# Moving one more embedding table from row gather to one-hot selection, and regularising the gather, transpose and dot schedule around it

A Trainium2 kernel in raw Bass, reviewed for correctness before it was run.

## The reference

~~~python
import numpy as np
import jax
import jax.numpy as jnp
def _softmax(x, axis=-1):
    return jax.nn.softmax(x, axis=axis)
def _gelu(x):
    return jax.nn.gelu(x, approximate=True)
def _silu(x):
    return jax.nn.silu(x)
def _sigmoid(x):
    return jax.nn.sigmoid(x)
def _layernorm(x, axis=-1, eps=1e-05):
    m = jnp.mean(x, axis=axis, keepdims=True)
    v = jnp.var(x, axis=axis, keepdims=True)
    return (x - m) / jnp.sqrt(v + eps)
def _scatter_add(tgt, idx, src, axis=0):
    return tgt.at[idx].add(src)
def _segment_sum(src, seg, n):
    return jax.ops.segment_sum(src, seg, n)
kernel_name = 'mk_dlrm_tower_d1_rec_r8_de08eb'
def setup_inputs(seed: int=0):
    np.random.seed(seed)
    _w = jnp.asarray
    def _rec_inputs():
        import jax
        import jax.numpy as jnp
        _tk = jax.random.key(seed)
        dense_ctx = jax.random.normal(jax.random.fold_in(_tk, 190), (512, 16), jnp.float32)
        ids = jnp.stack([jax.random.randint(jax.random.fold_in(_tk, 200 + f), (512,), 0, v, jnp.int32) for f, v in enumerate([1000, 1250, 1250, 125000, 12500, 1000, 12500, 12500, 12500, 12500, 1250, 1000, 1000, 1000, 1250, 12500, 1250, 1250, 1250, 12500, 12500, 1000, 1000, 1000, 1250, 1250, 1000, 1000, 1000, 1250, 1250, 1250])], axis=1)
        tbl_0 = 0.05 * jax.random.normal(jax.random.fold_in(_tk, 500 + 0), (1000, 128), jnp.float32)
        tbl_1 = 0.05 * jax.random.normal(jax.random.fold_in(_tk, 500 + 1), (1250, 128), jnp.float32)
        tbl_2 = 0.05 * jax.random.normal(jax.random.fold_in(_tk, 500 + 2), (1250, 128), jnp.float32)
        tbl_3 = 0.05 * jax.random.normal(jax.random.fold_in(_tk, 500 + 3), (125000, 128), jnp.float32)
        tbl_4 = 0.05 * jax.random.normal(jax.random.fold_in(_tk, 500 + 4), (12500, 128), jnp.float32)
        tbl_5 = 0.05 * jax.random.normal(jax.random.fold_in(_tk, 500 + 5), (1000, 128), jnp.float32)
        tbl_6 = 0.05 * jax.random.normal(jax.random.fold_in(_tk, 500 + 6), (12500, 128), jnp.float32)
        tbl_7 = 0.05 * jax.random.normal(jax.random.fold_in(_tk, 500 + 7), (12500, 128), jnp.float32)
        tbl_8 = 0.05 * jax.random.normal(jax.random.fold_in(_tk, 500 + 8), (12500, 128), jnp.float32)
        tbl_9 = 0.05 * jax.random.normal(jax.random.fold_in(_tk, 500 + 9), (12500, 128), jnp.float32)
        tbl_10 = 0.05 * jax.random.normal(jax.random.fold_in(_tk, 500 + 10), (1250, 128), jnp.float32)
        tbl_11 = 0.05 * jax.random.normal(jax.random.fold_in(_tk, 500 + 11), (1000, 128), jnp.float32)
        tbl_12 = 0.05 * jax.random.normal(jax.random.fold_in(_tk, 500 + 12), (1000, 128), jnp.float32)
        tbl_13 = 0.05 * jax.random.normal(jax.random.fold_in(_tk, 500 + 13), (1000, 128), jnp.float32)
        tbl_14 = 0.05 * jax.random.normal(jax.random.fold_in(_tk, 500 + 14), (1250, 128), jnp.float32)
        tbl_15 = 0.05 * jax.random.normal(jax.random.fold_in(_tk, 500 + 15), (12500, 128), jnp.float32)
        tbl_16 = 0.05 * jax.random.normal(jax.random.fold_in(_tk, 500 + 16), (1250, 128), jnp.float32)
        tbl_17 = 0.05 * jax.random.normal(jax.random.fold_in(_tk, 500 + 17), (1250, 128), jnp.float32)
        tbl_18 = 0.05 * jax.random.normal(jax.random.fold_in(_tk, 500 + 18), (1250, 128), jnp.float32)
        tbl_19 = 0.05 * jax.random.normal(jax.random.fold_in(_tk, 500 + 19), (12500, 128), jnp.float32)
        tbl_20 = 0.05 * jax.random.normal(jax.random.fold_in(_tk, 500 + 20), (12500, 128), jnp.float32)
        tbl_21 = 0.05 * jax.random.normal(jax.random.fold_in(_tk, 500 + 21), (1000, 128), jnp.float32)
        tbl_22 = 0.05 * jax.random.normal(jax.random.fold_in(_tk, 500 + 22), (1000, 128), jnp.float32)
        tbl_23 = 0.05 * jax.random.normal(jax.random.fold_in(_tk, 500 + 23), (1000, 128), jnp.float32)
        tbl_24 = 0.05 * jax.random.normal(jax.random.fold_in(_tk, 500 + 24), (1250, 128), jnp.float32)
        tbl_25 = 0.05 * jax.random.normal(jax.random.fold_in(_tk, 500 + 25), (1250, 128), jnp.float32)
        tbl_26 = 0.05 * jax.random.normal(jax.random.fold_in(_tk, 500 + 26), (1000, 128), jnp.float32)
        tbl_27 = 0.05 * jax.random.normal(jax.random.fold_in(_tk, 500 + 27), (1000, 128), jnp.float32)
        tbl_28 = 0.05 * jax.random.normal(jax.random.fold_in(_tk, 500 + 28), (1000, 128), jnp.float32)
        tbl_29 = 0.05 * jax.random.normal(jax.random.fold_in(_tk, 500 + 29), (1250, 128), jnp.float32)
        tbl_30 = 0.05 * jax.random.normal(jax.random.fold_in(_tk, 500 + 30), (1250, 128), jnp.float32)
        tbl_31 = 0.05 * jax.random.normal(jax.random.fold_in(_tk, 500 + 31), (1250, 128), jnp.float32)
        _rk = jax.random.fold_in(_tk, 7)
        W_top1 = 0.0441942 * jax.random.normal(jax.random.fold_in(_tk, 801), (512, 512), jnp.float32)
        W_top2 = 0.0441942 * jax.random.normal(jax.random.fold_in(_tk, 802), (512, 256), jnp.float32)
        W_top3 = 0.0625 * jax.random.normal(jax.random.fold_in(_tk, 803), (256, 1), jnp.float32)
        b_top1 = jnp.zeros((512,), jnp.float32)
        b_top2 = jnp.zeros((256,), jnp.float32)
        return (dense_ctx, ids, tbl_0, tbl_1, tbl_2, tbl_3, tbl_4, tbl_5, tbl_6, tbl_7, tbl_8, tbl_9, tbl_10, tbl_11, tbl_12, tbl_13, tbl_14, tbl_15, tbl_16, tbl_17, tbl_18, tbl_19, tbl_20, tbl_21, tbl_22, tbl_23, tbl_24, tbl_25, tbl_26, tbl_27, tbl_28, tbl_29, tbl_30, tbl_31, W_top1, b_top1, W_top2, b_top2, W_top3)
    dense_ctx, ids, tbl_0, tbl_1, tbl_2, tbl_3, tbl_4, tbl_5, tbl_6, tbl_7, tbl_8, tbl_9, tbl_10, tbl_11, tbl_12, tbl_13, tbl_14, tbl_15, tbl_16, tbl_17, tbl_18, tbl_19, tbl_20, tbl_21, tbl_22, tbl_23, tbl_24, tbl_25, tbl_26, tbl_27, tbl_28, tbl_29, tbl_30, tbl_31, W_top1, b_top1, W_top2, b_top2, W_top3 = _rec_inputs()
    def _L0_rec_setup():
        import jax, jax.numpy as jnp
        import numpy as np
        N_FEATS = 32
        EMBED_D = 128
        BATCH = 2048
        SELF_INTERACTION = False
        key = jax.random.key(seed)
        x = jax.random.normal(key, (BATCH, N_FEATS, EMBED_D), dtype=jnp.float32)
        return {'x': x}
    _L0_rec_all = _L0_rec_setup()
    _L0_rec_in = {k: v for k, v in _L0_rec_all.items() if k in ()}
    del _L0_rec_all
    return {'dense_ctx': dense_ctx, 'ids': ids, 'tbl_0': tbl_0, 'tbl_1': tbl_1, 'tbl_2': tbl_2, 'tbl_3': tbl_3, 'tbl_4': tbl_4, 'tbl_5': tbl_5, 'tbl_6': tbl_6, 'tbl_7': tbl_7, 'tbl_8': tbl_8, 'tbl_9': tbl_9, 'tbl_10': tbl_10, 'tbl_11': tbl_11, 'tbl_12': tbl_12, 'tbl_13': tbl_13, 'tbl_14': tbl_14, 'tbl_15': tbl_15, 'tbl_16': tbl_16, 'tbl_17': tbl_17, 'tbl_18': tbl_18, 'tbl_19': tbl_19, 'tbl_20': tbl_20, 'tbl_21': tbl_21, 'tbl_22': tbl_22, 'tbl_23': tbl_23, 'tbl_24': tbl_24, 'tbl_25': tbl_25, 'tbl_26': tbl_26, 'tbl_27': tbl_27, 'tbl_28': tbl_28, 'tbl_29': tbl_29, 'tbl_30': tbl_30, 'tbl_31': tbl_31, 'W_top1': W_top1, 'b_top1': b_top1, 'W_top2': W_top2, 'b_top2': b_top2, 'W_top3': W_top3}
def reference(dense_ctx, ids, tbl_0, tbl_1, tbl_2, tbl_3, tbl_4, tbl_5, tbl_6, tbl_7, tbl_8, tbl_9, tbl_10, tbl_11, tbl_12, tbl_13, tbl_14, tbl_15, tbl_16, tbl_17, tbl_18, tbl_19, tbl_20, tbl_21, tbl_22, tbl_23, tbl_24, tbl_25, tbl_26, tbl_27, tbl_28, tbl_29, tbl_30, tbl_31, W_top1, b_top1, W_top2, b_top2, W_top3):
    import jax
    import jax.numpy as jnp
    def _L0_rec_ref(x):
        import jax, jax.numpy as jnp
        import numpy as np
        N_FEATS = 32
        EMBED_D = 128
        BATCH = 2048
        SELF_INTERACTION = False
        B, N, D = x.shape
        dot = jnp.einsum('bnd,bmd->bnm', x, x)
        k = 0 if SELF_INTERACTION else 1
        iu, ju = jnp.triu_indices(N, k=k)
        flat = dot[:, iu, ju]
        return flat
    e = jnp.stack([tbl_0[ids[:, 0]], tbl_1[ids[:, 1]], tbl_2[ids[:, 2]], tbl_3[ids[:, 3]], tbl_4[ids[:, 4]], tbl_5[ids[:, 5]], tbl_6[ids[:, 6]], tbl_7[ids[:, 7]], tbl_8[ids[:, 8]], tbl_9[ids[:, 9]], tbl_10[ids[:, 10]], tbl_11[ids[:, 11]], tbl_12[ids[:, 12]], tbl_13[ids[:, 13]], tbl_14[ids[:, 14]], tbl_15[ids[:, 15]], tbl_16[ids[:, 16]], tbl_17[ids[:, 17]], tbl_18[ids[:, 18]], tbl_19[ids[:, 19]], tbl_20[ids[:, 20]], tbl_21[ids[:, 21]], tbl_22[ids[:, 22]], tbl_23[ids[:, 23]], tbl_24[ids[:, 24]], tbl_25[ids[:, 25]], tbl_26[ids[:, 26]], tbl_27[ids[:, 27]], tbl_28[ids[:, 28]], tbl_29[ids[:, 29]], tbl_30[ids[:, 30]], tbl_31[ids[:, 31]]], axis=1)
    z = _L0_rec_ref(e)
    z = z.reshape(z.shape[0], -1)
    h = jnp.concatenate([z, dense_ctx], axis=1)
    h = jnp.maximum(h @ W_top1 + b_top1, 0.0)
    h = jnp.maximum(h @ W_top2 + b_top2, 0.0)
    y = h @ W_top3
    return y
_drawn_inputs = setup_inputs
def setup_inputs(seed=0):
    import zlib
    import numpy as np
    out = dict(_drawn_inputs(seed))
    spreads = {'b_top1': (0.0, 0.1), 'b_top2': (0.0, 0.1)}
    factors = {}
    for name, (base, spread) in spreads.items():
        noise = np.random.default_rng([zlib.crc32(name.encode()), seed]).standard_normal(out[name].shape)
        drawn = base * np.exp(spread * noise) if base else spread * noise
        out[name] = jnp.asarray(drawn.astype(out[name].dtype))
    for name, factor in factors.items():
        out[name] = (out[name] * factor).astype(out[name].dtype)
    return out
~~~

## The kernel before

This version passed the check below.

~~~python
import concourse.bass as bass
from concourse import mybir
from contextlib import ExitStack
P = 128
B, F, D = 512, 32, 128
ROWS = [1000, 1250, 1250, 125000, 12500, 1000, 12500, 12500, 12500, 12500, 1250, 1000, 1000, 1000,
        1250, 12500, 1250, 1250, 1250, 12500, 12500, 1000, 1000, 1000, 1250, 1250, 1000, 1000,
        1000, 1250, 1250, 1250]
PICK = 15
PICKED = sorted(range(F), key=lambda f: (ROWS[f], f))[:PICK]
GATHERED = [f for f in range(F) if f not in PICKED]
SLOTS = GATHERED + PICKED
GF = len(GATHERED)
KR = [-(-ROWS[f] // P) for f in PICKED]
KRMAX = max(KR)
CHUNK0 = [sum(KR[:t]) for t in range(PICK + 1)]
STEPS = sorted(set(KR))
PIECE = 2
PIECES0 = KR[0] // PIECE
LOW_CUT, HOT_CUT = [4, 4, 2], [3]
def cut(k, sizes):
    at = [0]
    while at[-1] < k:
        at.append(min(k, at[-1] + sizes[min(len(at), len(sizes)) - 1]))
    return list(zip(at[:-1], at[1:]))
LOWS = [cut(KR[0], [PIECE])] + [cut(k, LOW_CUT) for k in KR[1:]]
LOW0 = [sum(len(p) for p in LOWS[:t]) for t in range(PICK + 1)]
BY_ACT = [2, 4, 5, 5, 5, 5, 5, 5, 5, 5, 5, 6, 6, 6, 6]
LEAD, AHEAD = 2, 2
TWOS = -(-PICK // 2)
ACT0 = [sum(BY_ACT[:t]) for t in range(PICK + 1)]
ACT_K0 = [KR[0] - BY_ACT[0]] + [0] * (PICK - 1)
DVE_K0 = [0] + BY_ACT[1:]
GRP, BLK = 64, 128
GROUPS, BLOCKS = B // GRP, B // BLK
TB, SUB = 4, 32
MORE = GF - 4 * TB
BANKS = 1 + BLK // SUB
NB = BLOCKS * BANKS
TILES = [TB if k % BANKS else MORE for k in range(NB)]
TILE0 = [sum(TILES[:k]) for k in range(NB + 1)]
TURNED = PICK - 1
TABLES_HELD, IDS_HELD, HOT, ROWS_HELD = 3, 4, 16, 4
NARROW = max(BY_ACT)
CTX = 16
PAIR_K = 16
PC = F * PAIR_K // P
H1, H2 = 512, 256
N1, N2 = H1 // P, H2 // P
PARTS = [(0, 2), (2, 3), (3, 4)]
def build(nc, row_ids, pick_ids, tables, lone, picked, context, w1, w2, small, y):
    f32, f32r, i32, i16 = mybir.dt.float32, mybir.dt.float32r, mybir.dt.int32, mybir.dt.int16
    ALU = mybir.AluOpType
    ACT = mybir.ActivationFunctionType
    ctx = ExitStack()
    with ctx:
        def sb(name, shape, dt):
            return ctx.enter_context(nc.sbuf_tensor(name, shape, dt))
        def pb(name):
            return ctx.enter_context(nc.psum_tensor(name, [P, B], f32))
        def sem(name):
            return ctx.enter_context(nc.semaphore(name))
        ident = sb("ident", [P, P], f32)
        id_sb = sb("id_sb", [P, 2, TILE0[NB]], i32)
        row_no = sb("row_no", [P, TILE0[NB]], i32)
        rows = sb("rows", [P, ROWS_HELD, TB, D], f32)
        emb = sb("emb", [P, B, F], f32)
        own_row_i = sb("own_row_i", [P, len(STEPS), KRMAX], i32)
        own_row = sb("own_row", [P, len(STEPS), KRMAX], f32)
        pick_id = sb("pick_id", [P, IDS_HELD, B], i16)
        home = sb("home", [P, 2, 2 * F, BLK // 4], f32)
        table = home[:, :, :, :].rearrange("p i c g -> p (i c g)")[:, 0:TABLES_HELD * KRMAX * D].rearrange(
            "p (t n) -> p t n", t=TABLES_HELD)
        high = sb("high", [P, TABLES_HELD, KRMAX * D], f32r)
        low = sb("low", [P, TABLES_HELD, KRMAX * D], f32r)
        onehot = sb("onehot", [P, HOT, B], f32r)
        narrow = sb("narrow", [P, 2, NARROW, B], mybir.dt.float16)
        dot_sb = home
        pairs = sb("pairs", [P, BLOCKS, 4, PC, BLK // 4], f32)
        w1_sb = sb("w1_sb", [P, PC, H1], f32)
        w2_sb = sb("w2_sb", [P, N1, H2], f32)
        small_sb = sb("small_sb", [P, N1 + 2 * N2], f32)
        h1 = sb("h1", [P, N1, B], f32)
        h2 = sb("h2", [P, N2, B], f32)
        y_row = sb("y_row", [1, B], f32)
        b1 = small_sb[:, 0:N1]
        b2 = small_sb[:, N1:N1 + N2]
        w3 = small_sb[:, N1 + N2:N1 + 2 * N2]
        turn_ps = [pb(f"turn_ps{i}") for i in range(2)]
        free_ps = [pb(f"free_ps{i}") for i in range(2)]
        two_ps = [ctx.enter_context(nc.psum_tensor(f"two_ps{i}", [P, 2, B], f32)) for i in range(2)]
        pick_ps = [two_ps[(TWOS - 1) % 2][:, i, :] for i in range(2)]
        dot_ps = [free_ps, [two_ps[TWOS % 2][:, i, :] for i in range(2)]]
        h1_ps = [[pick_ps[r % 2][:, BLK * n:BLK * (n + 1)] for n in range(N1)] for r in range(BLOCKS - 1)]
        h1_ps += [[bank[:, 0:BLK] for bank in (turn_ps[0], turn_ps[1], dot_ps[0][1], dot_ps[1][0])]]
        h2_ps = [[dot_ps[0][0][:, 2 * BLK * n:2 * BLK * (n + 1)] for n in range(N2)],
                 [pick_ps[1][:, BLK * n:BLK * (n + 1)] for n in range(N2)],
                 [bank[:, 0:BLK] for bank in (dot_ps[1][1], dot_ps[0][0])]]
        y_ps = [pick_ps[0][0:1, 0:2 * BLK], pick_ps[0][0:1, 2 * BLK:3 * BLK], pick_ps[1][0:1, 0:BLK]]
        last_dot_ps = [dot_ps[1][1], dot_ps[0][1]]
        LAST = BLOCKS - 1
        dot_out = [nc.dram_tensor(f"dot_out{r}", (4, F * (F + 1), BLK // 4), f32).ap() for r in range(BLOCKS)]
        row_ids_in = sem("row_ids_in")
        pick_ids_in = [sem(f"pick_ids_in{t}") for t in range(PICK)]
        piece_in = [sem(f"piece_in{j}") for j in range(PIECES0)]
        table_in = [sem(f"table_in{t}") for t in range(PICK)]
        context_in = sem("context_in")
        weights_in = sem("weights_in")
        rows_in = [sem(f"rows_in{i}") for i in range(ROWS_HELD)]
        late_rows_in = sem("late_rows_in")
        stored = sem("stored")
        ident_ready = sem("ident_ready")
        own_rows_made = sem("own_rows_made")
        own_row_ready = sem("own_row_ready")
        row_no_ready = sem("row_no_ready")
        high_ready = sem("high_ready")
        low_ready = sem("low_ready")
        onehot_dve = sem("onehot_dve")
        narrow_ready = sem("narrow_ready")
        onehot_act = sem("onehot_act")
        picked_done = sem("picked_done")
        pick_emb_ready = sem("pick_emb_ready")
        turned = sem("turned")
        emb_ready = sem("emb_ready")
        last_emb_dve = sem("last_emb_dve")
        dots = sem("dots")
        dots_act = sem("dots_act")
        dots_dve = sem("dots_dve")
        dots_stored = [sem(f"dots_stored{r}") for r in range(BLOCKS)]
        pairs_in = [sem(f"pairs_in{r}") for r in range(BLOCKS)]
        h1_done = sem("h1_done")
        h1_act = sem("h1_act")
        h1_dve = sem("h1_dve")
        h2_done = sem("h2_done")
        h2_act = sem("h2_act")
        h2_dve = sem("h2_dve")
        y_done = sem("y_done")
        y_copied = sem("y_copied")
        def width(t):
            return KR[t] * D
        def by_dve(t):
            return CHUNK0[t] - ACT0[t]
        def samples(part):
            r0, r1 = PARTS[part]
            return slice(BLK * r0, BLK * r1)
        def copy_dots(copy, grp, j):
            at = GRP // 4 * (grp % 2) + GRP // 8 * j
            return copy(dot_sb[:, grp // 2 % 2, :, at:at + GRP // 8],
                        dot_ps[grp % 2][j][:, :].rearrange("p (g c) -> p c g", c=2 * F))
        def dots_store(queue, r, s):
            queue.dma_start(dot_out[r][s, 0:F * F, :].rearrange("(a j) g -> a j g", j=F),
                            dot_sb[32 * s:32 * s + 32, r % 2, F * (s % 2):F * (s % 2) + F, :]
                            ).then_inc(dots_stored[r], 16)
        def pairs_load(queue, r, q):
            skewed = dot_out[r].rearrange("s (a x) g -> a s x g", x=F + 1)
            queue.dma_start(pairs[32 * q:32 * q + 32, r, :, :, :].rearrange("a s c g -> a s (c g)"),
                            skewed[:, :, 1 + PC * q:1 + PC * (q + 1), :].rearrange("a s c g -> a s (c g)")
                            ).then_inc(pairs_in[r], 16)
        def y_out(copy, r0, r1, sums):
            return copy(y_row[:, BLK * r0:BLK * r1].rearrange("p (r g s) -> p r s g", r=r1 - r0, s=4),
                        sums.rearrange("p (r s g) -> p r s g", r=r1 - r0, s=4))
        def copy_last_emb(copy, half):
            b0 = B - SUB + SUB // 2 * half
            return copy(emb[:, b0:b0 + SUB // 2, 0:4 * TB],
                        turn_ps[(NB - 1 + half) % 2][:, 0:2 * P].rearrange("p (b f) -> p b f", f=4 * TB))
        def copy_last_dots(copy, half):
            at = BLK // 4 - GRP // 8 + GRP // 16 * half
            return copy(dot_sb[:, LAST % 2, :, at:at + GRP // 16],
                        last_dot_ps[half][:, 0:B // 2].rearrange("p (g c) -> p c g", c=2 * F))
        block = ctx.enter_context(nc.Block())
        @block.sync
        def _(sp):
            def ids_load(t):
                if t >= IDS_HELD:
                    sp.wait_ge(onehot_dve, by_dve(t - IDS_HELD + 1))
                    sp.wait_ge(narrow_ready, ACT0[t - IDS_HELD + 1])
                sp.dma_start(pick_id[:, t % IDS_HELD, :], pick_ids[:, t, :]).then_inc(pick_ids_in[t], 16)
            def table_load(t):
                if t >= TABLES_HELD:
                    sp.wait_ge(low_ready, LOW0[t - TABLES_HELD + 1])
                sp.dma_start(table[:, t % TABLES_HELD, 0:width(t)],
                             picked[P * CHUNK0[t]:P * CHUNK0[t + 1], :].rearrange("(p k) d -> p (k d)", k=KR[t])
                             ).then_inc(table_in[t], 16)
            sp.dma_start(id_sb[:, :, :], row_ids).then_inc(row_ids_in, 16)
            first = picked[0:P * KR[0], :].rearrange("(p k) d -> p (k d)", k=KR[0])
            n = PIECE * D
            for j in range(PIECES0):
                sp.dma_start(table[:, 0, n * j:n * (j + 1)], first[:, n * j:n * (j + 1)]).then_inc(piece_in[j], 16)
            table_load(1)
            for t in range(2, PICK):
                ids_load(t)
                table_load(t)
            for r in range(BLOCKS):
                sp.dma_start(dot_out[r][:, F * F:F * F + CTX, :], context[r]).then_inc(context_in, 16)
            sp.dma_start(small_sb[:, :], small).then_inc(weights_in, 16)
            for c in (0, 2):
                sp.dma_start(w1_sb[:, c:c + 2, :], w1[:, c:c + 2, :]).then_inc(weights_in, 16)
            sp.dma_start(w2_sb[:, :, :], w2.rearrange("(c p) n -> p c n", p=P)).then_inc(weights_in, 16)
            sp.wait_ge(context_in, 16 * BLOCKS)
            def block_out(r):
                sp.wait_ge(dots_act, 2 * r + 2 + (r == LAST))
                sp.wait_ge(dots_dve, 2 * r + 2)
                for s in mine(r):
                    dots_store(sp, r, s)
            def block_in(r):
                sp.wait_ge(dots_stored[r], 64)
                for q in mine(r):
                    pairs_load(sp, r, q)
            def mine(r):
                return range(4 if r == 2 else 2)
            block_out(0)
            block_in(0)
            block_out(1)
            block_in(1)
            block_out(2)
            block_in(2)
            block_out(LAST)
            block_in(LAST)
            sp.wait_ge(y_copied, 3)
            sp.dma_start(y.rearrange("b o -> o b"), y_row[:, :]).then_inc(stored, 16)
            sp.wait_ge(stored, 16)
        @block.gpsimd
        def _(pool):
            for i, k in enumerate(STEPS):
                pool.iota(own_row_i[:, i, 0:k], [[1, k]], base=0, channel_multiplier=k).then_inc(own_rows_made, 1)
            pool.memset(ident[:, :], 0.0).then_inc(ident_ready, 1)
            pool.wait_ge(ident_ready, 1)
            pool.affine_select(out=ident[:, :], in_=ident[:, :], compare_op=ALU.not_equal, fill=1.0,
                               base=0, pattern=[[-1, P]], channel_multiplier=1).then_inc(ident_ready, 1)
            pool.wait_ge(row_ids_in, 16)
            for k in range(NB):
                if k == 1:
                    pool.wait_ge(row_no_ready, 1)
                if k >= ROWS_HELD:
                    pool.wait_ge(turned, k - ROWS_HELD + 1)
                for i in range(TILES[k]):
                    c = TILE0[k] + i
                    one_table = k % BANKS == 0
                    pool.indirect_dma_start(
                        rows[:, k % ROWS_HELD, i, :], None, lone if one_table else tables,
                        bass.IndirectOffsetOnAxis(ap=id_sb[:, 0, c:c + 1] if one_table else row_no[:, c:c + 1], axis=0)
                    ).then_inc(late_rows_in if k == NB - 1 and i >= TB // 2 else rows_in[k % ROWS_HELD], 16)
        @block.vector
        def _(dve):
            def split_low(t, a, b):
                at = t % TABLES_HELD
                dve.tensor_tensor(low[:, at, a:b], table[:, at, a:b], high[:, at, a:b],
                                  ALU.subtract).then_inc(low_ready, 1)
            def make_onehots(t, k0, k1):
                i = STEPS.index(KR[t])
                for k in range(k0, k1):
                    c = CHUNK0[t] + k
                    if c >= HOT:
                        dve.wait_ge(picked_done, c - HOT + 1)
                    dve.tensor_scalar(onehot[:, c % HOT, :], pick_id[:, t % IDS_HELD, :], own_row[:, i, k:k + 1], None,
                                      ALU.is_equal).then_inc(onehot_dve, 1)
            def make_narrow(t):
                i = STEPS.index(KR[t])
                if t >= 2:
                    dve.wait_ge(onehot_act, ACT0[t - 1])
                for n in range(BY_ACT[t]):
                    k = ACT_K0[t] + n
                    dve.tensor_scalar(narrow[:, t % 2, n, :], pick_id[:, t % IDS_HELD, :], own_row[:, i, k:k + 1], None,
                                      ALU.is_equal).then_inc(narrow_ready, 1)
            def relu(out, sums, bias, n):
                return dve.tensor_scalar(out, sums, bias[:, n:n + 1], 0.0, ALU.add, ALU.max)
            def dots_out(grp):
                dve.wait_ge(dots, 2 * grp + 2)
                if grp >= 4:
                    dve.wait_ge(dots_stored[grp // 2 - 2], 64)
                copy_dots(dve.tensor_copy, grp, 1).then_inc(dots_dve, 1)
            dve.wait_ge(own_rows_made, len(STEPS))
            for i, k in enumerate(STEPS):
                dve.tensor_copy(own_row[:, i, 0:k], own_row_i[:, i, 0:k]).then_inc(own_row_ready, 1)
            dve.wait_ge(row_ids_in, 16)
            dve.tensor_tensor(row_no[:, :], id_sb[:, 0, :], id_sb[:, 1, :].bitcast(f32), ALU.add).then_inc(row_no_ready, 1)
            dve.wait_ge(own_row_ready, len(STEPS))
            dve.wait_ge(pick_ids_in[0], 16)
            for j in range(PIECES0):
                make_onehots(0, PIECE * j, min(PIECE * (j + 1), KR[0] - BY_ACT[0]))
                if j == 1:
                    make_narrow(0)
                if j == PIECES0 - 1:
                    dve.wait_ge(pick_ids_in[1], 16)
                    make_narrow(1)
                    make_onehots(1, DVE_K0[1], DVE_K0[1] + AHEAD)
                dve.wait_ge(high_ready, j + 1)
                split_low(0, PIECE * D * j, PIECE * D * (j + 1))
            for t in range(1, PICK):
                if t + 1 < PICK:
                    dve.wait_ge(pick_ids_in[t + 1], 16)
                    make_narrow(t + 1)
                dve.wait_ge(pick_ids_in[t], 16)
                hots = cut(KR[t] - BY_ACT[t], HOT_CUT if t >= LEAD else [AHEAD, 3, KR[t]])
                if t < LEAD:
                    make_onehots(t, DVE_K0[t] + hots[1][0], DVE_K0[t] + hots[1][1])
                    hots = hots[2:]
                dve.wait_ge(high_ready, PIECES0 + t)
                if t >= TABLES_HELD:
                    dve.wait_ge(picked_done, CHUNK0[t - TABLES_HELD + 1])
                for i in range(max(len(hots), len(LOWS[t]))):
                    if i < len(LOWS[t]):
                        split_low(t, D * LOWS[t][i][0], D * LOWS[t][i][1])
                    if i < len(hots):
                        make_onehots(t, DVE_K0[t] + hots[i][0], DVE_K0[t] + hots[i][1])
            def relu1(r):
                dve.wait_ge(h1_done, r + 1)
                for n in range(N1):
                    last = relu(h1[:, n, BLK * r:BLK * (r + 1)], h1_ps[r][n], b1, n)
                last.then_inc(h1_dve, 1)
            for grp in range(GROUPS - 2):
                dots_out(grp)
            relu1(0)
            relu1(1)
            dots_out(GROUPS - 2)
            dve.wait_ge(turned, NB + 1)
            copy_last_emb(dve.tensor_copy, 1).then_inc(last_emb_dve, 1)
            dve.wait_ge(dots, 2 * GROUPS)
            copy_last_dots(dve.tensor_copy, 0).then_inc(dots_dve, 1)
            relu1(2)
            for part in (0, 1):
                dve.wait_ge(h2_done, part + 1)
                for n in range(N2):
                    last = relu(h2[:, n, samples(part)], h2_ps[part][n], b2, n)
                last.then_inc(h2_dve, 1)
            for n in (1, 3):
                dve.wait_ge(h1_done, BLOCKS + n)
                relu(h1[:, n, samples(2)], h1_ps[LAST][n], b1, n).then_inc(h1_dve, 1)
            dve.wait_ge(h2_done, 4)
            relu(h2[:, 1, samples(2)], h2_ps[2][1], b2, 1).then_inc(h2_dve, 1)
            dve.wait_ge(y_done, 2)
            y_out(dve.tensor_copy, 2, 3, y_ps[1]).then_inc(y_copied, 1)
        @block.scalar
        def _(act):
            def copy(out, in_):
                return act.activation(out, in_, ACT.Copy)
            def relu(out, sums, bias, n):
                return act.activation(out, sums, ACT.Relu, bias=bias[:, n:n + 1])
            def split_high(t):
                act.wait_ge(table_in[t], 16)
                if t >= TABLES_HELD:
                    act.wait_ge(picked_done, CHUNK0[t - TABLES_HELD + 1])
                at = t % TABLES_HELD
                copy(high[:, at, 0:width(t)], table[:, at, 0:width(t)]).then_inc(high_ready, 1)
            def make_onehots(t):
                act.wait_ge(narrow_ready, ACT0[t + 1])
                c0, n0 = CHUNK0[t] + ACT_K0[t], 0
                while n0 < BY_ACT[t]:
                    at = (c0 + n0) % HOT
                    n = min(BY_ACT[t] - n0, HOT - at)
                    if c0 + n0 + n > HOT:
                        act.wait_ge(picked_done, c0 + n0 + n - HOT)
                    act.activation(onehot[:, at:at + n, :], narrow[:, t % 2, n0:n0 + n, :], ACT.Copy).then_inc(onehot_act, n)
                    n0 += n
            def pick_out(two):
                t0, t1 = 2 * two, min(2 * two + 2, PICK)
                act.wait_ge(picked_done, CHUNK0[t1])
                copy(emb[:, :, GF + t0:GF + t1],
                     two_ps[two % 2][:, 0:t1 - t0, :].rearrange("p t b -> p b t")).then_inc(pick_emb_ready, 1)
            def pick_alone(t):
                act.wait_ge(picked_done, CHUNK0[t + 1])
                copy(emb[:, :, GF + t], two_ps[t // 2 % 2][:, t % 2, :]).then_inc(pick_emb_ready, 1)
            def emb_out(k):
                act.wait_ge(turned, k + 1)
                r, u = divmod(k, BANKS)
                if u == 0:
                    out = emb[:, BLK * r:BLK * (r + 1), 4 * TB:GF]
                    in_ = turn_ps[k % 2][:, 0:MORE * P].rearrange("p (f b) -> p b f", f=MORE)
                else:
                    b0 = BLK * r + SUB * (u - 1)
                    out = emb[:, b0:b0 + SUB, 0:4 * TB].rearrange("p b (i f) -> p i b f", i=TB)
                    in_ = turn_ps[k % 2][:, :].rearrange("p (i b f) -> p i b f", i=TB, f=4)
                copy(out, in_).then_inc(emb_ready, 1)
            def dots_out(grp):
                act.wait_ge(dots, 2 * grp + 1)
                if grp >= 4:
                    act.wait_ge(dots_stored[grp // 2 - 2], 64)
                copy_dots(copy, grp, 0).then_inc(dots_act, 1)
            for t in range(2):
                act.dma_start(pick_id[:, t, :], pick_ids[:, t, :]).then_inc(pick_ids_in[t], 16)
            for j in range(PIECES0):
                act.wait_ge(piece_in[j], 16)
                n = PIECE * D
                copy(high[:, 0, n * j:n * (j + 1)], table[:, 0, n * j:n * (j + 1)]).then_inc(high_ready, 1)
            make_onehots(0)
            split_high(1)
            make_onehots(1)
            split_high(2)
            for t in range(PICK):
                if t + 2 < PICK:
                    make_onehots(t + 2)
                if t >= 2 * TWOS - 4:
                    pick_alone(t)
                elif t % 2:
                    pick_out(t // 2)
                if t:
                    emb_out(t - 1)
                if t + 3 < PICK:
                    split_high(t + 3)
            def half_out(r):
                act.wait_ge(dots_act, 2 * r + 2)
                act.wait_ge(dots_dve, 2 * r + 2)
                for s in (2, 3):
                    dots_store(act, r, s)
            def half_in(r):
                act.wait_ge(dots_stored[r], 64)
                for q in (2, 3):
                    pairs_load(act, r, q)
            dots_out(0)
            dots_out(1)
            half_out(0)
            emb_out(TURNED)
            dots_out(2)
            dots_out(3)
            half_in(0)
            for k in range(TURNED + 1, NB - 5):
                emb_out(k)
            half_out(1)
            dots_out(4)
            dots_out(5)
            emb_out(NB - 5)
            emb_out(NB - 4)
            half_in(1)
            dots_out(6)
            emb_out(NB - 3)
            emb_out(NB - 2)
            dots_out(7)
            act.wait_ge(turned, NB)
            copy_last_emb(copy, 0).then_inc(emb_ready, 1)
            act.wait_ge(dots, 2 * GROUPS + 1)
            copy_last_dots(copy, 1).then_inc(dots_act, 1)
            act.wait_ge(dots_dve, GROUPS)
            act.wait_ge(dots_act, GROUPS + 1)
            for s in (2, 3):
                dots_store(act, LAST, s)
            act.wait_ge(dots_stored[LAST], 64)
            for q in (2, 3):
                pairs_load(act, LAST, q)
            for n in (0, 2):
                act.wait_ge(h1_done, BLOCKS + n)
                relu(h1[:, n, samples(2)], h1_ps[LAST][n], b1, n).then_inc(h1_act, 1)
            act.wait_ge(y_done, 1)
            y_out(copy, 0, 2, y_ps[0]).then_inc(y_copied, 1)
            act.wait_ge(h2_done, 3)
            relu(h2[:, 0, samples(2)], h2_ps[2][0], b2, 0).then_inc(h2_act, 1)
            act.wait_ge(y_done, 3)
            y_out(copy, 3, 4, y_ps[2]).then_inc(y_copied, 1)
        @block.tensor
        def _(pe):
            def pick(t):
                if t >= 4:
                    pe.wait_ge(pick_emb_ready, t // 2 - 1)
                at, out = t % TABLES_HELD, two_ps[t // 2 % 2][:, t % 2, :]
                for k in range(KR[t]):
                    c = CHUNK0[t] + k
                    for i, (first, _) in enumerate(LOWS[t]):
                        if k == first:
                            pe.wait_ge(low_ready, LOW0[t] + i + 1)
                    if 0 <= k - ACT_K0[t] < BY_ACT[t]:
                        pe.wait_ge(onehot_act, ACT0[t] + k - ACT_K0[t] + 1)
                    else:
                        pe.wait_ge(onehot_dve, by_dve(t) + k - DVE_K0[t] + 1)
                    pe.matmul(out, high[:, at, D * k:D * (k + 1)], onehot[:, c % HOT, :],
                              start=(k == 0), stop=False)
                    pe.matmul(out, low[:, at, D * k:D * (k + 1)], onehot[:, c % HOT, :],
                              start=False, stop=(k == KR[t] - 1)).then_inc(picked_done, 1)
            def turn(k):
                pe.wait_ge(rows_in[k % ROWS_HELD], 16 * sum(TILES[k % ROWS_HELD:k + 1:ROWS_HELD]))
                if k >= 2:
                    pe.wait_ge(emb_ready, k - 1)
                for i in range(TILES[k]):
                    last = pe.transpose(turn_ps[k % 2][:, i * P:(i + 1) * P], rows[:, k % ROWS_HELD, i, :], ident[:, :])
                last.then_inc(turned, 1)
            def last_turn(half):
                k = NB - 1
                if half:
                    pe.wait_ge(late_rows_in, 16 * TB // 2)
                else:
                    pe.wait_ge(rows_in[k % ROWS_HELD], 16 * (sum(TILES[k % ROWS_HELD:k + 1:ROWS_HELD]) - TB // 2))
                pe.wait_ge(emb_ready, k - 1 + half)
                for i in range(2):
                    last = pe.transpose(turn_ps[(k + half) % 2][:, i * P:(i + 1) * P],
                                        rows[:, k % ROWS_HELD, 2 * half + i, :], ident[:, :])
                last.then_inc(turned, 1)
            def dot(grp, j):
                r, half = divmod(2 * grp + j, BANKS - 1)
                pe.wait_ge(emb_ready, BANKS * r + half + 2)
                if grp >= 2:
                    if j == 0:
                        pe.wait_ge(dots_act, grp - 1)
                    else:
                        pe.wait_ge(dots_dve, grp - 1)
                dot_pairs(dot_ps[grp % 2][j], GRP * grp + GRP // 2 * j, GRP // 4)
            def dot_pairs(bank, b0, n):
                for i in range(n):
                    g, h = divmod(i, 2)
                    e = emb[:, b0 + 2 * i:b0 + 2 * i + 2, :].rearrange("p b f -> p (b f)")
                    out = bank[64 * h:64 * h + 64, 64 * g:64 * g + 64]
                    last = pe.matmul(out, e, e, start=True, stop=True, tile_position=(0, 64 * h))
                last.then_inc(dots, 1)
            def last_dot(half):
                if half:
                    pe.wait_ge(last_emb_dve, 1)
                    pe.wait_ge(dots_dve, GROUPS - 1)
                else:
                    pe.wait_ge(emb_ready, NB)
                    pe.wait_ge(dots_dve, GROUPS - 2)
                dot_pairs(last_dot_ps[half], B - SUB + SUB // 2 * half, GRP // 8)
            def dot_group(grp):
                dot(grp, 0)
                dot(grp, 1)
            def sum1(r, n):
                for c in range(PC):
                    last = pe.matmul(h1_ps[r][n], w1_sb[:, c, n * P:(n + 1) * P], pairs[:, r:r + 1, :, c, :],
                                     start=(c == 0), stop=(c == PC - 1))
                return last
            def layer1(r):
                pe.wait_ge(pairs_in[r], 64)
                for n in range(N1):
                    last = sum1(r, n)
                last.then_inc(h1_done, 1)
            def sum2(part, n, c):
                return pe.matmul(h2_ps[part][n], w2_sb[:, c, n * P:(n + 1) * P], h1[:, c, samples(part)],
                                 start=(c == 0), stop=(c == N1 - 1))
            def sum3(part):
                for c in range(N2):
                    last = pe.matmul(y_ps[part], w3[:, c:c + 1], h2[:, c, samples(part)],
                                     start=(c == 0), stop=(c == N2 - 1))
                return last
            pe.wait_ge(ident_ready, 2)
            for t in range(PICK):
                pick(t)
                if t:
                    turn(t - 1)
            turn(TURNED)
            pe.wait_ge(pick_emb_ready, TWOS + 1)
            dot_group(0)
            dot_group(1)
            dot_group(2)
            dot_group(3)
            for k in range(TURNED + 1, NB - 5):
                turn(k)
            dot_group(4)
            dot_group(5)
            turn(NB - 5)
            turn(NB - 4)
            dot(6, 0)
            pe.wait_ge(weights_in, 64)
            layer1(0)
            layer1(1)
            turn(NB - 3)
            turn(NB - 2)
            dot(6, 1)
            dot(7, 0)
            last_turn(0)
            pe.wait_ge(pairs_in[2], 64)
            pe.wait_ge(h1_dve, 1)
            sum1(2, 0)
            last_dot(0)
            last_turn(1)
            sum1(2, 1)
            last_dot(1)
            sum1(2, 2)
            sum1(2, 3).then_inc(h1_done, 1)
            pe.wait_ge(h1_dve, 2)
            pe.wait_ge(dots_act, GROUPS - 1)
            for n in range(N2):
                for c in range(N1):
                    last = sum2(0, n, c)
            last.then_inc(h2_done, 1)
            pe.wait_ge(h1_dve, 3)
            for n in range(N2):
                for c in range(N1):
                    last = sum2(1, n, c)
            last.then_inc(h2_done, 1)
            pe.wait_ge(pairs_in[LAST], 64)
            pe.wait_ge(emb_ready, NB)
            pe.wait_ge(dots_dve, GROUPS)
            pe.wait_ge(dots_act, GROUPS + 1)
            for n in range(N1):
                sum1(LAST, n).then_inc(h1_done, 1)
            pe.wait_ge(h2_dve, 2)
            sum3(0).then_inc(y_done, 1)
            for c in range(N1):
                if c % 2:
                    pe.wait_ge(h1_dve, BLOCKS + c // 2)
                else:
                    pe.wait_ge(h1_act, 1 + c // 2)
                for n in range(N2):
                    last = sum2(2, n, c)
                    if c == N1 - 1:
                        last.then_inc(h2_done, 1)
            pe.wait_ge(y_copied, 1)
            sum3(1).then_inc(y_done, 1)
            pe.wait_ge(h2_act, 1)
            pe.wait_ge(h2_dve, 3)
            sum3(2).then_inc(y_done, 1)
def layout(inputs):
    import numpy as np
    ids = np.asarray(inputs["ids"])
    tbl = [np.asarray(inputs[f"tbl_{f}"]) for f in range(F)]
    start = np.cumsum([0] + [ROWS[f] for f in GATHERED])[:GF].astype(np.float32)
    def by_gather(a):
        tiles = []
        for r in range(BLOCKS):
            of = a[BLK * r:BLK * (r + 1)]
            tiles += [of[:, f] for f in range(4 * TB, GF)]
            tiles += [of[SUB * u:SUB * (u + 1), 4 * i:4 * i + 4].reshape(P) for u in range(BLK // SUB) for i in range(TB)]
        tiles[-TB:] = [of[BLK - SUB + 8 * i:BLK - SUB + 8 * i + 8, 0:4 * TB].reshape(P) for i in range(TB)]
        return np.stack(tiles, axis=1)
    starts = by_gather(np.broadcast_to(start, (B, GF)))
    row_ids = np.stack([by_gather(ids[:, GATHERED]), starts.view(ids.dtype)], axis=1)
    order = np.arange(B).reshape(BLOCKS, BLK // 4, 4).transpose(0, 2, 1).reshape(B)
    context = np.asarray(inputs["dense_ctx"])[order].T.reshape(CTX, BLOCKS, 4, BLK // 4).transpose(1, 2, 0, 3)
    w_top1 = np.asarray(inputs["W_top1"])
    place = np.zeros((F, F), np.int64)
    iu, ju = np.triu_indices(F, k=1)
    place[iu, ju] = place[ju, iu] = np.arange(len(iu))
    w1 = np.zeros((F, PAIR_K, H1), w_top1.dtype)
    for a in range(F - 1):
        for k in range(PAIR_K):
            i, j = divmod((F + 1) * a + k + 1, F)
            w1[a, k] = w_top1[place[SLOTS[i], SLOTS[j]]]
    w1[F - 1] = w_top1[len(iu):]
    small = np.concatenate([np.asarray(inputs["b_top1"]).reshape(N1, P).T,
                            np.asarray(inputs["b_top2"]).reshape(N2, P).T,
                            np.asarray(inputs["W_top3"]).reshape(N2, P).T], axis=1)
    return {
        "row_ids": np.ascontiguousarray(row_ids),
        "pick_ids": np.ascontiguousarray(np.broadcast_to(
            np.ascontiguousarray(ids[:, PICKED].T).view(np.int16)[:, ::2], (P, PICK, B))),
        "tables": np.concatenate([tbl[f] for f in GATHERED[:4 * TB]]),
        "lone": tbl[GATHERED[4 * TB]],
        "picked": np.concatenate([np.pad(tbl[f], ((0, P * k - ROWS[f]), (0, 0))) for f, k in zip(PICKED, KR)]),
        "context": np.ascontiguousarray(context),
        "w1": np.ascontiguousarray(w1.reshape(F, 4, PC, H1).transpose(1, 0, 2, 3).reshape(P, PC, H1)),
        "w2": np.asarray(inputs["W_top2"]),
        "small": np.ascontiguousarray(small),
    }
def kernel(**inputs):
    import concourse.bacc as bacc
    from concourse.bass_utils import run_bass_kernel_spmd
    nc = bacc.Bacc("TRN2", target_bir_lowering=False, num_devices=1)
    arrays = layout(inputs)
    aps = [nc.dram_tensor(n, a.shape, mybir.dt.from_np(a.dtype), kind="ExternalInput").ap()
           for n, a in arrays.items()]
    y = nc.dram_tensor("y", (B, 1), mybir.dt.float32, kind="ExternalOutput").ap()
    build(nc, *aps, y)
    return run_bass_kernel_spmd(nc, [arrays], core_ids=[0]).results[0]["y"]
~~~

## The change

The kernel now selects 16 of the 32 tables by one-hot matmul and gathers the other 16 by indirect DMA, so each gather bank is four full tiles covering 32 samples of 16 features. That removes the odd single-table bank, the `lone` input and the uneven tile counts. Turns trail picks by `LAG = 3`, and seven row buffers are held, so the gathers have time to land before TensorE needs them. Thirteen of the sixteen banks are then transposed inside the pick loop, and the dot groups can follow one another directly.

~~~diff
--- before.py
+++ after.py
@@ -5,9 +5,9 @@
 B, F, D = 512, 32, 128
 ROWS = [1000, 1250, 1250, 125000, 12500, 1000, 12500, 12500, 12500, 12500, 1250, 1000, 1000, 1000,
         1250, 12500, 1250, 1250, 1250, 12500, 12500, 1000, 1000, 1000, 1250, 1250, 1000, 1000,
         1000, 1250, 1250, 1250]
-PICK = 15
+PICK = 16
 PICKED = sorted(range(F), key=lambda f: (ROWS[f], f))[:PICK]
 GATHERED = [f for f in range(F) if f not in PICKED]
 SLOTS = GATHERED + PICKED
 GF = len(GATHERED)
@@ -24,32 +24,30 @@
         at.append(min(k, at[-1] + sizes[min(len(at), len(sizes)) - 1]))
     return list(zip(at[:-1], at[1:]))
 LOWS = [cut(KR[0], [PIECE])] + [cut(k, LOW_CUT) for k in KR[1:]]
 LOW0 = [sum(len(p) for p in LOWS[:t]) for t in range(PICK + 1)]
-BY_ACT = [2, 4, 5, 5, 5, 5, 5, 5, 5, 5, 5, 6, 6, 6, 6]
+BY_ACT = [2, 4, 5, 5, 5, 5, 5, 5, 5, 5, 5, 6, 6, 6, 6, 6]
 LEAD, AHEAD = 2, 2
 TWOS = -(-PICK // 2)
 ACT0 = [sum(BY_ACT[:t]) for t in range(PICK + 1)]
 ACT_K0 = [KR[0] - BY_ACT[0]] + [0] * (PICK - 1)
 DVE_K0 = [0] + BY_ACT[1:]
 GRP, BLK = 64, 128
 GROUPS, BLOCKS = B // GRP, B // BLK
 TB, SUB = 4, 32
-MORE = GF - 4 * TB
-BANKS = 1 + BLK // SUB
+BANKS = BLK // SUB
 NB = BLOCKS * BANKS
-TILES = [TB if k % BANKS else MORE for k in range(NB)]
-TILE0 = [sum(TILES[:k]) for k in range(NB + 1)]
-TURNED = PICK - 1
-TABLES_HELD, IDS_HELD, HOT, ROWS_HELD = 3, 4, 16, 4
+TILES = NB * TB
+LAG = 3
+TABLES_HELD, IDS_HELD, HOT, ROWS_HELD = 3, 4, 16, 7
 NARROW = max(BY_ACT)
 CTX = 16
 PAIR_K = 16
 PC = F * PAIR_K // P
 H1, H2 = 512, 256
 N1, N2 = H1 // P, H2 // P
 PARTS = [(0, 2), (2, 3), (3, 4)]
-def build(nc, row_ids, pick_ids, tables, lone, picked, context, w1, w2, small, y):
+def build(nc, row_ids, pick_ids, tables, picked, context, w1, w2, small, y):
     f32, f32r, i32, i16 = mybir.dt.float32, mybir.dt.float32r, mybir.dt.int32, mybir.dt.int16
     ALU = mybir.AluOpType
     ACT = mybir.ActivationFunctionType
     ctx = ExitStack()
@@ -60,10 +58,10 @@
             return ctx.enter_context(nc.psum_tensor(name, [P, B], f32))
         def sem(name):
             return ctx.enter_context(nc.semaphore(name))
         ident = sb("ident", [P, P], f32)
-        id_sb = sb("id_sb", [P, 2, TILE0[NB]], i32)
-        row_no = sb("row_no", [P, TILE0[NB]], i32)
+        id_sb = sb("id_sb", [P, 2, TILES], i32)
+        row_no = sb("row_no", [P, TILES], i32)
         rows = sb("rows", [P, ROWS_HELD, TB, D], f32)
         emb = sb("emb", [P, B, F], f32)
         own_row_i = sb("own_row_i", [P, len(STEPS), KRMAX], i32)
         own_row = sb("own_row", [P, len(STEPS), KRMAX], f32)
@@ -226,20 +224,17 @@
             pool.memset(ident[:, :], 0.0).then_inc(ident_ready, 1)
             pool.wait_ge(ident_ready, 1)
             pool.affine_select(out=ident[:, :], in_=ident[:, :], compare_op=ALU.not_equal, fill=1.0,
                                base=0, pattern=[[-1, P]], channel_multiplier=1).then_inc(ident_ready, 1)
-            pool.wait_ge(row_ids_in, 16)
+            pool.wait_ge(row_no_ready, 1)
             for k in range(NB):
-                if k == 1:
-                    pool.wait_ge(row_no_ready, 1)
                 if k >= ROWS_HELD:
                     pool.wait_ge(turned, k - ROWS_HELD + 1)
-                for i in range(TILES[k]):
-                    c = TILE0[k] + i
-                    one_table = k % BANKS == 0
+                for i in range(TB):
+                    c = TB * k + i
                     pool.indirect_dma_start(
-                        rows[:, k % ROWS_HELD, i, :], None, lone if one_table else tables,
-                        bass.IndirectOffsetOnAxis(ap=id_sb[:, 0, c:c + 1] if one_table else row_no[:, c:c + 1], axis=0)
+                        rows[:, k % ROWS_HELD, i, :], None, tables,
+                        bass.IndirectOffsetOnAxis(ap=row_no[:, c:c + 1], axis=0)
                     ).then_inc(late_rows_in if k == NB - 1 and i >= TB // 2 else rows_in[k % ROWS_HELD], 16)
         @block.vector
         def _(dve):
             def split_low(t, a, b):
@@ -361,16 +356,10 @@
                 act.wait_ge(picked_done, CHUNK0[t + 1])
                 copy(emb[:, :, GF + t], two_ps[t // 2 % 2][:, t % 2, :]).then_inc(pick_emb_ready, 1)
             def emb_out(k):
                 act.wait_ge(turned, k + 1)
-                r, u = divmod(k, BANKS)
-                if u == 0:
-                    out = emb[:, BLK * r:BLK * (r + 1), 4 * TB:GF]
-                    in_ = turn_ps[k % 2][:, 0:MORE * P].rearrange("p (f b) -> p b f", f=MORE)
-                else:
-                    b0 = BLK * r + SUB * (u - 1)
-                    out = emb[:, b0:b0 + SUB, 0:4 * TB].rearrange("p b (i f) -> p i b f", i=TB)
-                    in_ = turn_ps[k % 2][:, :].rearrange("p (i b f) -> p i b f", i=TB, f=4)
+                out = emb[:, SUB * k:SUB * (k + 1), 0:GF].rearrange("p b (i f) -> p i b f", i=TB)
+                in_ = turn_ps[k % 2][:, :].rearrange("p (i b f) -> p i b f", i=TB, f=4)
                 copy(out, in_).then_inc(emb_ready, 1)
             def dots_out(grp):
                 act.wait_ge(dots, 2 * grp + 1)
                 if grp >= 4:
@@ -388,14 +377,14 @@
             split_high(2)
             for t in range(PICK):
                 if t + 2 < PICK:
                     make_onehots(t + 2)
-                if t >= 2 * TWOS - 4:
+                if t >= PICK - 2:
                     pick_alone(t)
                 elif t % 2:
                     pick_out(t // 2)
-                if t:
-                    emb_out(t - 1)
+                if t >= LAG:
+                    emb_out(t - LAG)
                 if t + 3 < PICK:
                     split_high(t + 3)
             def half_out(r):
                 act.wait_ge(dots_act, 2 * r + 2)
@@ -408,19 +397,14 @@
                     pairs_load(act, r, q)
             dots_out(0)
             dots_out(1)
             half_out(0)
-            emb_out(TURNED)
             dots_out(2)
             dots_out(3)
             half_in(0)
-            for k in range(TURNED + 1, NB - 5):
-                emb_out(k)
             half_out(1)
             dots_out(4)
             dots_out(5)
-            emb_out(NB - 5)
-            emb_out(NB - 4)
             half_in(1)
             dots_out(6)
             emb_out(NB - 3)
             emb_out(NB - 2)
@@ -464,28 +448,27 @@
                               start=(k == 0), stop=False)
                     pe.matmul(out, low[:, at, D * k:D * (k + 1)], onehot[:, c % HOT, :],
                               start=False, stop=(k == KR[t] - 1)).then_inc(picked_done, 1)
             def turn(k):
-                pe.wait_ge(rows_in[k % ROWS_HELD], 16 * sum(TILES[k % ROWS_HELD:k + 1:ROWS_HELD]))
+                pe.wait_ge(rows_in[k % ROWS_HELD], 16 * TB * (k // ROWS_HELD + 1))
                 if k >= 2:
                     pe.wait_ge(emb_ready, k - 1)
-                for i in range(TILES[k]):
+                for i in range(TB):
                     last = pe.transpose(turn_ps[k % 2][:, i * P:(i + 1) * P], rows[:, k % ROWS_HELD, i, :], ident[:, :])
                 last.then_inc(turned, 1)
             def last_turn(half):
                 k = NB - 1
                 if half:
                     pe.wait_ge(late_rows_in, 16 * TB // 2)
                 else:
-                    pe.wait_ge(rows_in[k % ROWS_HELD], 16 * (sum(TILES[k % ROWS_HELD:k + 1:ROWS_HELD]) - TB // 2))
+                    pe.wait_ge(rows_in[k % ROWS_HELD], 16 * (TB * (k // ROWS_HELD + 1) - TB // 2))
                 pe.wait_ge(emb_ready, k - 1 + half)
                 for i in range(2):
                     last = pe.transpose(turn_ps[(k + half) % 2][:, i * P:(i + 1) * P],
                                         rows[:, k % ROWS_HELD, 2 * half + i, :], ident[:, :])
                 last.then_inc(turned, 1)
             def dot(grp, j):
-                r, half = divmod(2 * grp + j, BANKS - 1)
-                pe.wait_ge(emb_ready, BANKS * r + half + 2)
+                pe.wait_ge(emb_ready, 2 * grp + j + 1)
                 if grp >= 2:
                     if j == 0:
                         pe.wait_ge(dots_act, grp - 1)
                     else:
@@ -529,22 +512,13 @@
                 return last
             pe.wait_ge(ident_ready, 2)
             for t in range(PICK):
                 pick(t)
-                if t:
-                    turn(t - 1)
-            turn(TURNED)
+                if t >= LAG:
+                    turn(t - LAG)
             pe.wait_ge(pick_emb_ready, TWOS + 1)
-            dot_group(0)
-            dot_group(1)
-            dot_group(2)
-            dot_group(3)
-            for k in range(TURNED + 1, NB - 5):
-                turn(k)
-            dot_group(4)
-            dot_group(5)
-            turn(NB - 5)
-            turn(NB - 4)
+            for grp in range(GROUPS - 2):
+                dot_group(grp)
             dot(6, 0)
             pe.wait_ge(weights_in, 64)
             layer1(0)
             layer1(1)
@@ -603,9 +577,8 @@
     def by_gather(a):
         tiles = []
         for r in range(BLOCKS):
             of = a[BLK * r:BLK * (r + 1)]
-            tiles += [of[:, f] for f in range(4 * TB, GF)]
             tiles += [of[SUB * u:SUB * (u + 1), 4 * i:4 * i + 4].reshape(P) for u in range(BLK // SUB) for i in range(TB)]
         tiles[-TB:] = [of[BLK - SUB + 8 * i:BLK - SUB + 8 * i + 8, 0:4 * TB].reshape(P) for i in range(TB)]
         return np.stack(tiles, axis=1)
     starts = by_gather(np.broadcast_to(start, (B, GF)))
@@ -629,9 +602,8 @@
         "row_ids": np.ascontiguousarray(row_ids),
         "pick_ids": np.ascontiguousarray(np.broadcast_to(
             np.ascontiguousarray(ids[:, PICKED].T).view(np.int16)[:, ::2], (P, PICK, B))),
         "tables": np.concatenate([tbl[f] for f in GATHERED[:4 * TB]]),
-        "lone": tbl[GATHERED[4 * TB]],
         "picked": np.concatenate([np.pad(tbl[f], ((0, P * k - ROWS[f]), (0, 0))) for f, k in zip(PICKED, KR)]),
         "context": np.ascontiguousarray(context),
         "w1": np.ascontiguousarray(w1.reshape(F, 4, PC, H1).transpose(1, 0, 2, 3).reshape(P, PC, H1)),
         "w2": np.asarray(inputs["W_top2"]),
~~~

## The check

The check is the build for the chip, then a run in the instruction-level simulator with its race detector on. The run must end, and the outputs must be finite and agree with the reference within bounds. The ways it can end:

A. it passes
B. a data race: two accesses to the same memory (SBUF, PSUM or DRAM) that nothing orders, a PSUM bank conflict among them
C. a semaphore race: a wait that different increments can meet, or an increment or clear that is not ordered with a wait and can change what the wait sees
D. deadlock or hang: instructions wait on each other for ever, whether the build finds the cycle, the simulator stops, or the run times out
E. NaN or inf turns up in an output or on the way
F. wrong values: finite, but they differ from the reference by more than the check allows
G. a read of memory that was never written or still holds another tile's data, or an access out of bounds
H. the build refuses the kernel: no space, an operand or instruction that the hardware rules do not allow, or a check of the builder such as low-precision accumulation
I. the chip stops the program with an error

## The review, before the run

**Constants.** Eleven tables have 1000 rows and twelve have 1250. `PICKED` is therefore 11 tables of 8 chunks and 5 of 10, so `CHUNK0[16]` is 138. `BY_ACT` has 16 entries. `GF` is 16, `NB` is 16 and `TILES` is 64. `by_gather` yields 4·4·4 = 64 columns, matching `id_sb`. No use of `MORE`, `TILE0`, `TURNED` or `lone` survives, and the keys of `layout` follow `build`'s new parameter order.

**Row buffers.** Bank k uses slot k % 7. Pool waits `turned >= k - ROWS_HELD + 1`, which is exactly the earlier reader of that slot. `turn(k)` waits for 64·(k//7+1): 64 at k=0, 128 at k=7, 192 at k=14. The last bank, 15, is in slot 1. That slot receives 4+4+2 DMAs on `rows_in[1]`, or 160, and the wait is 16·(12−2) = 160. The other two DMAs use `late_rows_in` and are awaited at 32. Each refill follows a completed wait on the old total, so no partial increments mix.

**Indices.** Pool now reads only `row_no`, behind `row_no_ready`, which VectorE raises after `row_ids_in`. Row numbers stay below 233,750, so the fp32 add is exact.

**Turn banks.** `turn(k)` waits `emb_ready >= k-1`, meaning `emb_out(k-2)` has drained the same bank. The loop runs turns and `emb_out` for 0..12 on both engines; 13 and 14 follow, then the two halves. `turned` reaches 16 and 17 and `emb_ready` reaches 16, as the tail expects. `NB-1` is still odd, so the halves keep their banks.

**Pick banks.** Tables 0–13 go out in seven pairs and 14 and 15 alone. That makes nine increments, matching `pick_emb_ready, TWOS + 1`. `pick(14)` waits for 6, so `pick_out(5)` has drained `two_ps[1]`. While ScalarE reads table 14, TensorE writes table 15 in the other bank. `layer1` and the dots reuse these banks only after the wait for nine.

**Dots.** Group `grp`, half `j` covers 32-sample bank 2·grp+j and waits `emb_ready >= 2 * grp + j + 1`. `dot(6, 0)` needs 13, and the loop supplies 0..12. The waits on `dots_act` and `dots_dve` still cover bank reuse.

**Deadlock.** The tightest one-hot wait is `make_onehots(15)` in ScalarE's trip 13: 128+6−16 = 118 = `CHUNK0[14]`, so pick(13) must finish. Pick(13)'s ScalarE one-hots come from trip 11 and its high part from trip 10. The turn before it, `turn(9)`, needs `emb_out(7)` from trip 10. After the loop, `layer1(1)` needs `half_in(1)`, which ScalarE issues before it waits for turns 13 and 14. No cycle appears.

**Aliasing.** `dot_sb` overlays `table`. The first dot follows every pick, hence every `low_ready` and every table read. Block reuse waits for `dots_stored`.

**Layout and numerics.** Tile column b·4+f with tile i maps to feature 4i+f in `emb_out`. Picked feature `GF + t` matches `SLOTS`, which places `w1`. The high-plus-low selection is unchanged.

**Least trusted: SBUF space.** `rows` grows from 8,192 to 14,336 bytes per partition. The main terms are `emb` 65,536, `onehot` 32,768, `high` and `low` 30,720, `home` 16,384, `rows` 14,336 and `narrow` 12,288. All tensors come to 212,416. The Trainium skill's SBUF page gives 224 KiB active less 16 KiB of descriptor scratch, or 212,992. The margin is 576 bytes, which holds 32-byte padding of `own_row_i` and `own_row` and a few small constants. PSUM remains at eight banks.

Chances: A 88%, B 2%, C 1%, D 2%, E 0.5%, F 1%, G 0.5%, H 4.5%, I 0.5%.

Forecast: A

## The result

The version passed the check. It also gave the right result on a Trainium2 chip.

## Why

The earlier version passed, so what needs explaining is the regrouping: 16 picked tables, 16 gathered, 16 banks of four tiles, and turns that trail picks by three. No run with a part left out is shown. The slips below are worked from the code and were not run.

**Pick copies against dots.** TensorE starts the dots after `pe.wait_ge(pick_emb_ready, TWOS + 1)`, which is nine. ScalarE copies tables 0 to 13 as seven pairs, then 14 and 15 alone, through `if t >= PICK - 2:`. That is nine increments, and table 15's copy is the ninth.

`TWOS` was already 8 before the change. Had the old test `t >= 2 * TWOS - 4` stayed, tables 12 to 15 would go out alone, giving six pairs and four singles. The wait for nine would then be met before table 15's copy, and the first dots could read an `emb` column still to be written.

**Where the loop ends and the tail begins.** Both engines guard with `if t >= LAG:`. With 16 trips and `LAG = 3`, the loop runs turns and `emb_out` for banks 0 to 12. The tail names `NB - 3` and `NB - 2`, which are 13 and 14, then the two halves of 15.

With a lag of 4, bank 12 would be skipped. TensorE has `dot(6, 0)` before `turn(NB - 3)`, and that dot waits for `emb_ready` 13. ScalarE has `emb_out(NB - 3)` after `dots_out(6)`, so the count would stay at 12 and TensorE would wait for ever.

**Dots against transposed banks.** A dot half covers 32 samples, exactly one new bank. `pe.wait_ge(emb_ready, 2 * grp + j + 1)` therefore asks for that bank and all before it. Without the `+ 1` the wait would stop one copy short, and for banks 13 and 14, whose copies come in the tail, no other wait on TensorE covers the copy that the dot reads.

**Gather slots.** Bank k refills slot k % 7 only after `pool.wait_ge(turned, k - ROWS_HELD + 1)`, so the last reader of the slot has finished. TensorE waits for the slot's whole total, `16 * TB * (k // ROWS_HELD + 1)`. For bank 15, in slot 1, the first half needs 16·(12−2) = 160. The other two gathers count on `late_rows_in`. A refill cannot begin before the previous total was met, so no partial sum can satisfy a wait early.

**The one-hot loop.** In trip 13 ScalarE's `make_onehots(15)` waits for 118 finished chunks, the end of `pick(13)`. The ScalarE inputs of that pick come from trips 10 and 11. It also waits for `make_narrow(15)`, at the head of VectorE's trip 14, which waits for `pick_ids_in[15]` and, of ScalarE's work, for nothing later than `make_onehots(13)` in trip 11. VectorE's trip 13 before it needs `picked_done` no higher than 102, inside `pick(12)`. Each wait points to earlier work.

**Indices.** With `lone` gone, every gather uses `row_no`, and `pool.wait_ge(row_no_ready, 1)` now stands before the loop. The concatenated gathered tables hold 233,750 rows, so the fp32 offsets stay exact.

**Space.** The declared SBUF tensors come to 212,416 bytes per partition. The Trainium skill's "SBUF — State Buffer" page leaves 212,992 after the descriptor scratch. One row buffer takes 2,048 bytes, so by that figure `ROWS_HELD` of 8 would not fit.

The evidence does not settle the allocator's exact total, nor whether seven buffers and a lag of three give better speed: no timing is shown.

## On a chip

On silicon the gathers land in an order of their own; the Trainium skill's "DMA: Bandwidth & Descriptors" page says only the full semaphore count means that all data has landed, and the code waits for each slot's full total. This version's chip run gave the right result, but how many runs or timings that covers is not shown.

## The review in hindsight

The forecast was right. Three counts decided it: "That makes nine increments, matching `pick_emb_ready, TWOS + 1`", the loop's "0..12 on both engines; 13 and 14 follow", and the slot 1 total of 160 for the last bank. Those are the couplings that the change had to move together, and the review put numbers to each.

The space estimate was also useful. It summed every tensor, found 576 bytes of margin, and placed the largest share of the remaining doubt, 4.5 of 12 points, on a build refusal. The build accepted it.

One real gap lies in the deadlock paragraph. It follows ScalarE and TensorE but leaves VectorE out, although `make_onehots(15)` first waits on `narrow_ready` and `pick(13)` needs `low_ready` and `onehot_dve`. Following `make_narrow(15)` back to `make_onehots(13)`, and VectorE's trip 13 back to `pick(12)`, closes that side. Calling the trip 13 wait "the tightest" is also loose: in trips 10, 11 and 12 ScalarE likewise waits for the whole pick of the same number. Neither changes the verdict.

## What to carry to other kernels

When a change regroups work, recount every semaphore whose total depended on the old grouping, the fixed totals in consumers first: here a wait on `TWOS + 1` stayed unchanged while the way its nine increments arise did not. Where a loop hands over to a hand-written tail, check that the loop's last index and the tail's first meet with no gap or repeat on each engine. When buffers grow, sum all on-chip tensors against the usable size. Follow cross-engine waits through every engine that feeds them.
